# A change to a kernel

A Trainium2 kernel in Tile for eight cores. Each change is traced through the code before it is run; then its result is given, and at the end why.

## The inputs

From the reference program:

~~~python
kernel_name = 'mk_xattn_ffn_d1_seqx_r4_8d5bec'
~~~

The reference program's inputs, by name, type and shape, before any split over the cores:

~~~text
x: bfloat16 [64, 128, 256]
ctx_768: bfloat16 [64, 128, 192]
L0_xattn_Wq: bfloat16 [256, 1024]
L0_xattn_Wk: bfloat16 [192, 1024]
L0_xattn_Wv: bfloat16 [192, 1024]
L0_xattn_Wo: bfloat16 [1024, 256]
L0_xattn_bo: bfloat16 [256]
L0_xattn_q_down: bfloat16 [256, 32]
L0_xattn_q_up: bfloat16 [32, 1024]
L0_xattn_q_alpha: bfloat16 [1]
L0_xattn_k_down: bfloat16 [192, 32]
L0_xattn_k_up: bfloat16 [32, 1024]
L0_xattn_k_alpha: bfloat16 [1]
L0_xattn_v_down: bfloat16 [192, 32]
L0_xattn_v_up: bfloat16 [32, 1024]
L0_xattn_v_alpha: bfloat16 [1]
L0_xattn_o_down: bfloat16 [1024, 32]
L0_xattn_o_up: bfloat16 [32, 256]
L0_xattn_o_alpha: bfloat16 [1]
L0_xattn_Wk_ipa: bfloat16 [192, 1024]
L0_xattn_Wv_ipa: bfloat16 [192, 1024]
L0_ffn_w1: bfloat16 [1024, 256]
L0_ffn_conv_w: bfloat16 [1024, 1, 3]
L0_ffn_conv_b: bfloat16 [1024]
L0_ffn_w2: bfloat16 [256, 1024]
~~~

## The kernel

This version passes the check below.

~~~python
from contextlib import ExitStack
import concourse.bass as bass
import concourse.tile as tile
from concourse import mybir
from concourse.libnrt import PhysicalAddress
from concourse.kernels.custom_comms.operand import get_peer_info
F32 = mybir.dt.float32
BF = mybir.dt.bfloat16
FP16 = mybir.dt.float16
ALU = mybir.AluOpType
ACTF = mybir.ActivationFunctionType
AX = mybir.AxisListType
ET = mybir.EngineType
MAGIC = 12582912.0
SHIFT = 48.0
RANKS = 8
NODE = 128
def input_shard_spec():
    s = (("core_a", "core_b", "hbm"), None, None)
    return {"x": s, "ctx_768": s}
def _routes():
    phys_of = {PhysicalAddress.from_phys(p).to_logical(): p for p in range(NODE)}
    return phys_of
class Plan:
    def __init__(self):
        self.steps = {}
    def add(self, name, fn):
        self.steps[name] = fn
    def play(self, order, warm):
        todo = dict(self.steps)
        for name in order.split():
            if name.startswith("+"):
                warm(int(name[1:]))
            else:
                todo.pop(name)()
        assert not todo, todo
ORDER = """
ln0 ctx0 +2 fqa ctxL0 +1 fq10 lnz0 v001 k12 v100 v101 v011 ln1 k13 v111 fq11 k11 qa0 v010 zT0 D ctx1 qb0 k01 fq01 ikv1 ctxL1 ikv0 k02 k00 fq00 k03
v000 w11 x10 q03 lnz1 q00 q10 q12 x11 w13 zT1 q01 w15 q13 q11 w17 s0 k10 v110 w16 q02 foa s2 pv0 s1 fo6 fo0 pv1 s3 fo4 vw0 pv2 s4 ips0 t00 pv3 s5 fo2
ipn0 pv4 t01 s6 ipt0 vw2 s7 k20 k23 q23 k22 v201 v200 w10 q21 k21 w12 vw4 v210 pv5 vw6 q22 vwd q20 pv6 t10 s8 ips2 pv7 s9 ips1 v211 pv8 s10 t11 ipn1
s11 wo_0 ipn2 v310 v300 qa1 k30 k33 wo0 q32 c10 q30 v301 ipt1 ipt2 k32 wo_2 c20 w14 wo1 c30 k31 q33 q31 v311 tr0 ips3 pv9 cv00 c11 t20 pv10 s12 cv01
c21 wo_4 ipn3 s13 mxa0 pv11 ipt3 cv02 c31 t21 s14 pv12 cv03 wo2 tr1 mx0 pv13 s15 qb1 cv10 tr30 t30 cv11 c12 bc0 wo_6 cv12 mxa1 c13 w20 c22 vq0 pv14
w21 cv13 c32 pv15 mm0_ +3 tr2 +2 cv20 mx1 c23 gd tr31 mm0 cv21 c33 bc1 gs t31 mxa2 cv22 vq1 tr3 wo_7 cv23 c14 cv30 c24 mx2 mm1_ tr32 cv31 c34 mm1 bc2
+1 tr4 vq2 mxa3 +6 cv40 mx3 tr33 mm2_ cv41 mxa4 mm2 bc3 mx4 vq3 +4 tr34 +1 mm3 bc4 vq4 +4 mm4
"""
def kernel(tc, ins, outs):
    nc = tc.nc
    x, ctx = ins["x"], ins["ctx_768"]
    A = {k[len("L0_xattn_"):]: v for k, v in ins.items() if k.startswith("L0_xattn_")}
    w1, conv_w, conv_b, w2 = (ins["L0_ffn_" + n] for n in ("w1", "conv_w", "conv_b", "w2"))
    out_v = outs[0][:, :, :].rearrange("(r b) q d -> q r b d", r=RANKS)
    with (
        tc.tile_pool(name="const", bufs=1) as cp,
        tc.tile_pool(name="small", bufs=3) as sp,
        tc.tile_pool(name="work", bufs=2) as wp,
        tc.tile_pool(name="dram", bufs=1, space=bass.MemoryType.DRAM) as dp,
        tc.tile_pool(name="psA", bufs=2, space=bass.MemoryType.PSUM) as pa,
        tc.tile_pool(name="psB", bufs=4, space=bass.MemoryType.PSUM) as pb,
    ):
        early = ExitStack()
        ep = early.enter_context(tc.tile_pool(name="early", bufs=1))
        def const(shape, dt, name):
            return cp.tile(shape, dt, name=name)
        def scratch(shape, dt, name, tag=None):
            return ep.tile(shape, dt, name=name, tag=tag or name)
        x_sb = const([128, 8, 256], BF, "x_sb")
        c_sb = scratch([128, 8, 192], BF, "c_sb")
        wq_sb = scratch([128, 2, 1024], BF, "wq_sb")
        qd = scratch([128, 2, 32], BF, "qd")
        qu = scratch([32, 1024], BF, "qu")
        alq = const([32, 1], BF, "alq")
        alkv = const([128, 1], BF, "alkv")
        kvd1 = const([128, 128], BF, "kvd1")
        kvd2 = const([64, 128], BF, "kvd2")
        wk1 = const([128, 1024], BF, "wk1")
        wk2 = const([128, 1024], BF, "wk2")
        wv1 = const([128, 1024], BF, "wv1")
        wv2 = const([128, 1024], BF, "wv2")
        wki1 = scratch([128, 1024], BF, "wki1")
        wki2 = scratch([64, 1024], BF, "wki2")
        wvi1 = scratch([128, 1024], BF, "wvi1")
        wvi2 = scratch([64, 1024], BF, "wvi2")
        wo_sb = scratch([128, 8, 256], BF, "wo_sb")
        od = scratch([128, 8, 32], BF, "od")
        ou = scratch([32, 256], BF, "ou")
        alo = const([32, 1], BF, "alo")
        bo_b = const([128, 256], BF, "bo_b")
        w1_sb = scratch([128, 8, 256], BF, "w1_sb")
        w2_sb = scratch([128, 2, 1024], BF, "w2_sb")
        cw = const([128, 8, 3], BF, "cw")
        cb = const([128, 8], BF, "cb")
        ld = nc.sync.dma_start
        la = nc.scalar.dma_start
        ctx_v = ctx[:, :, :].rearrange("b q d -> q b d")
        x_v = x[:, :, :].rearrange("b q d -> q b d")
        lg = nc.gpsimd.dma_start
        ident = const([128, 128], BF, "ident")
        nc.gpsimd.memset(ident[:], 0.0)
        nc.gpsimd.affine_select(out=ident[:], in_=ident[:], compare_op=ALU.not_equal, fill=1.0,
                                base=0, pattern=[[-1, 128]], channel_multiplier=1)
        ld(out=c_sb[:, 0:4], in_=ctx_v[:, 0:4])
        la(out=x_sb[:, 0:4], in_=x_v[:, 0:4])
        for i, n in enumerate(("k", "v")):
            c0 = 64 + 32 * i
            ld(out=kvd1[:, c0:c0 + 32], in_=A[n + "_down"][0:128, :])
            la(out=kvd2[:, c0:c0 + 32], in_=A[n + "_down"][128:192, :])
        la(out=wk1[:], in_=A["Wk"][0:128, :])
        ld(out=wk2[0:64], in_=A["Wk"][128:192, :])
        ld(out=qd[:], in_=A["q_down"][:, :].rearrange("(k p) r -> p k r", p=128))
        la(out=qu[:], in_=A["q_up"][:, :])
        for i, n in enumerate(("k", "v")):
            c0 = 64 + 32 * i
            lg(out=alkv[c0:c0 + 32, :], in_=A[n + "_alpha"][:].partition_broadcast(32))
        lg(out=alq[:], in_=A["q_alpha"][:].partition_broadcast(32))
        la(out=wk2[64:96], in_=A["k_up"][:, :])
        ld(out=wq_sb[:], in_=A["Wq"][:, :].rearrange("(k p) n -> p k n", p=128))
        ld(out=wv1[:], in_=A["Wv"][0:128, :])
        ld(out=wv2[0:64], in_=A["Wv"][128:192, :])
        lg(out=wv2[96:128], in_=A["v_up"][:, :])
        ld(out=c_sb[:, 4:8], in_=ctx_v[:, 4:8])
        ld(out=x_sb[:, 4:8], in_=x_v[:, 4:8])
        ld(out=w1_sb[:], in_=w1[:, :].rearrange("(j p) d -> p j d", p=128))
        ld(out=wki1[:], in_=A["Wk_ipa"][0:128, :])
        ld(out=wki2[:], in_=A["Wk_ipa"][128:192, :])
        ld(out=wvi1[:], in_=A["Wv_ipa"][0:128, :])
        ld(out=wvi2[:], in_=A["Wv_ipa"][128:192, :])
        ld(out=wo_sb[:], in_=A["Wo"][:, :].rearrange("(t p) n -> p t n", p=128))
        ld(out=od[:], in_=A["o_down"][:, :].rearrange("(t p) r -> p t r", p=128))
        ld(out=ou[:], in_=A["o_up"][:, :])
        ld(out=alo[:], in_=A["o_alpha"][:].partition_broadcast(32))
        ld(out=bo_b[:], in_=A["bo"][:].partition_broadcast(128))
        ld(out=cw[:], in_=conv_w[:, :, :].rearrange("(j p) o k -> p j (o k)", p=128))
        ld(out=cb[:], in_=conv_b[:].rearrange("(j p) -> p j", p=128))
        ld(out=w2_sb[:], in_=w2[:, :].rearrange("(k p) n -> p k n", p=128))
        ones = const([128, 128], BF, "ones")
        onesf = const([128, 128], F32, "onesf")
        nhalf = const([128, 8], F32, "nhalf")
        nshift = const([128, 1], F32, "nshift")
        warm = const([128, 512], BF, "warm")
        nc.vector.memset(warm[:].bitcast(mybir.dt.uint32), 0)
        def keep_warm(n):
            p = pb.tile([128, 512], F32, name="pwarm", tag="B") if n else None
            for _ in range(n):
                nc.tensor.matmul(p[:], lhsT=warm[:, 0:128], rhs=warm[:], start=True, stop=True)
        nc.vector.memset(kvd1[:, 0:64], 0.0)
        nc.vector.memset(kvd2[:, 0:64], 0.0)
        nc.vector.memset(nhalf[:], -0.5)
        nc.vector.memset(nshift[:], -SHIFT)
        zT = const([128, 2, 1024], BF, "zT")
        cT1 = const([128, 8, 128], BF, "cT1")
        cT2 = const([128, 8, 128], BF, "cT2")
        cI1 = const([128, 8, 4], BF, "cI1")
        cI2 = const([64, 8, 4], BF, "cI2")
        V = const([128, 2, 2, 16, 65], BF, "V")
        Kbd = const([128, 8, 8, 8], BF, "Kbd")
        Vb = const([128, 8, 8, 8], BF, "Vb")
        VW = const([128, 4, 256], BF, "VW")
        PiT = const([128, 8, 128], BF, "PiT")
        x1 = const([128, 8, 256], F32, "x1")
        xqT = const([128, 2, 8, 130], BF, "xqT")
        res = const([128, 8, 256], BF, "res")
        ril = const([128, 8, 2, 2, 4], F32, "ril")
        vw_d = dp.tile([8, 8, 8, 256], BF, name="vw_d")
        nc.vector.memset(cT1[:, :, 124:128], 0.0)
        nc.vector.memset(cT2[0:64, :, 124:128], 0.0)
        nc.vector.memset(wk2[96:128], 0.0)
        nc.vector.memset(wv2[64:96], 0.0)
        vone = V[:, :, :, :, 64:65].rearrange("p s b h o -> p (s b) (h o)")
        nc.gpsimd.memset(vone, 1.0)
        nc.gpsimd.affine_select(out=vone, in_=vone, compare_op=ALU.is_ge, fill=0.0, base=123,
                                pattern=[[0, 4], [0, 16]], channel_multiplier=-1)
        nc.gpsimd.memset(Kbd[:].bitcast(mybir.dt.uint32), 0)
        nc.gpsimd.memset(Vb[:].bitcast(mybir.dt.uint32), 0)
        nc.gpsimd.memset(PiT[:].bitcast(mybir.dt.uint32), 0)
        nc.gpsimd.memset(xqT[:, :, :, 0:1], 0.0)
        nc.gpsimd.memset(xqT[:, :, :, 129:130], 0.0)
        nc.gpsimd.memset(ones[:], 1.0)
        nc.gpsimd.memset(onesf[:], 1.0)
        st1 = const([128, 8, 6], F32, "st1")
        mv1 = const([128, 8, 2], F32, "mv1")
        ve1 = const([128, 8], F32, "ve1")
        rs1 = const([128, 8], F32, "rs1")
        def ln1(g):
            bs = range(4 * g, 4 * g + 4)
            sl = slice(4 * g, 4 * g + 4)
            for b in bs:
                nc.vector.bn_stats(out=st1[:, b], in_=x_sb[:, b])
                nc.vector.bn_aggr(out=mv1[:, b], in_=st1[:, b])
            nc.vector.tensor_scalar_add(ve1[:, sl], mv1[:, sl, 1], 1e-5)
            nc.gpsimd.tensor_tensor(out=rs1[:, sl], in0=ve1[:, sl], in1=nhalf[:, sl], op=ALU.pow)
        zs = {}
        def ln1z(g):
            bs = range(4 * g, 4 * g + 4)
            z = wp.tile([128, 4, 256], BF, name="z")
            for i, b in enumerate(bs):
                nc.vector.tensor_scalar(out=z[:, i], in0=x_sb[:, b], scalar1=mv1[:, b, 0:1],
                                        scalar2=rs1[:, b:b + 1], op0=ALU.subtract, op1=ALU.mult)
            zs[g] = z
        def ln1t(g):
            z = zs[g]
            pt = pb.tile([128, 2, 4, 128], BF, name="pt", tag="B")
            for i in range(4):
                for k in range(2):
                    nc.tensor.transpose(pt[:, k, i, :], z[:, i, k * 128:(k + 1) * 128], ident[:])
            nc.vector.tensor_copy(zT[:, :, g * 512:(g + 1) * 512], pt[:].rearrange("p k b q -> p k (b q)"))
        def ctxT(g):
            sl = slice(4 * g, 4 * g + 4)
            pc = pb.tile([128, 2, 4, 128], BF, name="pc", tag="B")
            for i in range(4):
                b = 4 * g + i
                nc.tensor.transpose(pc[:, 0, i, :], c_sb[:, b, 0:128], ident[:])
                nc.tensor.transpose(pc[0:64, 1, i, :], c_sb[:, b, 128:192], ident[:])
            nc.vector.tensor_copy(cT1[:, sl, 0:124], pc[:, 0, :, 0:124])
            nc.scalar.copy(cT2[0:64, sl, 0:124], pc[0:64, 1, :, 0:124])
            nc.scalar.copy(cI1[:, sl, :], pc[:, 0, :, 124:128])
            nc.scalar.copy(cI2[:, sl, :], pc[0:64, 1, :, 124:128])
        def ctxL(g):
            sl = slice(4 * g, 4 * g + 4)
            pl = pb.tile([128, 512], F32, name="pl", tag="B")
            nc.tensor.matmul(pl[:], lhsT=kvd1[:], rhs=cT1[:, sl, :], start=True, stop=False)
            nc.tensor.matmul(pl[:], lhsT=kvd2[:], rhs=cT2[0:64, sl, :], start=False, stop=True)
            nc.vector.tensor_scalar(out=cT2[64:128, sl, :], in0=pl[64:128].rearrange("p (b q) -> p b q", b=4),
                                    scalar1=alkv[64:128, :], scalar2=1.0 / 32, op0=ALU.mult, op1=ALU.mult)
        wqe = const([128, 2, 1024], BF, "wqe")
        qdT = scratch([32, 256], BF, "qdT")
        def foldq_a():
            p = pb.tile([32, 256], BF, name="p_qd", tag="B")
            for k in range(2):
                nc.tensor.transpose(p[:, k * 128:(k + 1) * 128], qd[:, k, :], ident[:])
            nc.vector.tensor_scalar(out=qdT[:], in0=p[:], scalar1=alq[:], scalar2=1.0 / 32, op0=ALU.mult, op1=ALU.mult)
        def foldq_b(hf, k):
            pq = pb.tile([128, 512], F32, name="pq", tag="B")
            cs = slice(hf * 512, hf * 512 + 512)
            nc.tensor.matmul(pq[:], lhsT=qdT[:, k * 128:(k + 1) * 128], rhs=qu[:, cs], start=True, stop=False)
            nc.tensor.matmul(pq[:], lhsT=ident[:], rhs=wq_sb[:, k, cs], start=False, stop=True)
            (nc.vector.tensor_copy if k else nc.scalar.copy)(wqe[:, k, cs], pq[:])
        woe = const([128, 8, 256], BF, "woe")
        odT = scratch([32, 1024], BF, "odT")
        def foldo_a():
            p = pb.tile([32, 1024], BF, name="p_od", tag="B")
            for t in range(8):
                nc.tensor.transpose(p[:, t * 128:(t + 1) * 128], od[:, t, :], ident[:])
            nc.vector.tensor_scalar(out=odT[:], in0=p[:], scalar1=alo[:], scalar2=1.0 / 32, op0=ALU.mult, op1=ALU.mult)
        def foldo_b(t):
            pq = pb.tile([128, 2, 256], F32, name="po", tag="B")
            for i in range(2):
                nc.tensor.matmul(pq[:, i], lhsT=odT[:, (t + i) * 128:(t + i + 1) * 128], rhs=ou[:], start=True, stop=False)
                nc.tensor.matmul(pq[:, i], lhsT=ident[:], rhs=wo_sb[:, t + i], start=False, stop=True)
            nc.scalar.copy(woe[:, t:t + 2], pq[:])
        qks = {}
        def proj(g):
            ts = slice(g * 256, (g + 1) * 256)
            sl = slice(2 * g, 2 * g + 2)
            if g not in qks:
                qks[g] = (wp.tile([128, 8, 256], BF, name="qT"), wp.tile([128, 8, 256], BF, name="kT"))
            qT, kT = qks[g]
            def pk(tt):
                p = pb.tile([128, 2, 256], F32, name="pjk", tag="B")
                for i in range(2):
                    cs = slice((2 * tt + i) * 128, (2 * tt + i + 1) * 128)
                    nc.tensor.matmul(p[:, i], lhsT=wk1[:, cs], rhs=cT1[:, sl, :], start=True, stop=False)
                    nc.tensor.matmul(p[:, i], lhsT=wk2[:, cs], rhs=cT2[:, sl, :], start=False, stop=True)
                nc.vector.tensor_copy(kT[:, 2 * tt:2 * tt + 2], p[:])
            def pq(tt):
                p = pb.tile([128, 2, 256], F32, name="pjq", tag="B")
                for i in range(2):
                    cs = slice((2 * tt + i) * 128, (2 * tt + i + 1) * 128)
                    for k in range(2):
                        nc.tensor.matmul(p[:, i], lhsT=wqe[:, k, cs], rhs=zT[:, k, ts], start=k == 0, stop=k == 1)
                nc.scalar.copy(qT[:, 2 * tt:2 * tt + 2], p[:])
            def pv(i, hf):
                b = 2 * g + i
                cs = slice(hf * 512, hf * 512 + 512)
                p = pb.tile([128, 512], F32, name="pjv", tag="B")
                nc.tensor.matmul(p[:], lhsT=cT1[:, b, :], rhs=wv1[:, cs], start=True, stop=False)
                nc.tensor.matmul(p[:], lhsT=cT2[:, b, :], rhs=wv2[:, cs], start=False, stop=True)
                dst = V[:, g % 2, i, hf * 8:hf * 8 + 8, 0:64]
                (nc.scalar.copy if hf else nc.vector.tensor_copy)(dst, p[:].rearrange("p (h d) -> p h d", d=64))
            return pk, pq, pv
        def ipa_kv(which):
            w_1, w_2, dst = ((wki1, wki2, Kbd), (wvi1, wvi2, Vb))[which]
            p = pb.tile([128, 8, 8, 4], F32, name="pki", tag="B")
            for t in range(8):
                cs = slice(t * 128, (t + 1) * 128)
                nc.tensor.matmul(p[:, t], lhsT=w_1[:, cs], rhs=cI1[:], start=True, stop=False)
                nc.tensor.matmul(p[:, t], lhsT=w_2[:, cs], rhs=cI2[:], start=False, stop=True)
            nc.vector.tensor_copy(dst[0:64, :, :, 0:4], p[0:64])
            nc.vector.tensor_copy(dst[64:128, :, :, 4:8], p[64:128])
        vwt = {}
        def ipa_vw(t):
            if t == 0:
                vwt[0] = scratch([64, 8, 256], BF, "vws", "tmp4")
            vws = vwt[0]
            p = pb.tile([64, 2, 256], F32, name="pvw", tag="B")
            for i in range(2):
                nc.tensor.matmul(p[:, i], lhsT=Vb[:, t + i].rearrange("p b c -> p (b c)"), rhs=woe[:, t + i, :], start=True, stop=True)
            nc.scalar.copy(vws[:, t:t + 2], p[:])
        def vw_dma():
            vws = vwt[0]
            for b in range(8):
                (ld if b % 2 else la)(out=vw_d[b].rearrange("t c n -> c t n"), in_=vws[b * 8:(b + 1) * 8])
            vsrc = vw_d[:].rearrange("(g r) t c n -> r (t c) g n", r=2)
            for r in range(2):
                (ld if r else la)(out=VW[64 * r:64 * r + 64], in_=vsrc[r])
        pis = {}
        def ipa_s(g):
            qT = qks[g][0]
            p = pb.tile([128, 2, 8, 8], F32, name="psi", tag="B")
            for i in range(2):
                for t in range(8):
                    nc.tensor.matmul(p[:, i, t], lhsT=qT[:, t, i * 128:(i + 1) * 128], rhs=Kbd[:, t, 2 * g + i, :], start=True, stop=True)
            s4 = p[:].rearrange("p b t (h j) -> p (b t h) j", j=4)
            mx = sp.tile([128, 32], F32, name="imx")
            nc.vector.tensor_reduce(out=mx[:], in_=s4, axis=AX.X, op=ALU.max)
            sd = wp.tile([128, 32, 4], F32, name="isd")
            nc.vector.tensor_tensor(out=sd[:], in0=s4, in1=mx[:].unsqueeze(2).to_broadcast([128, 32, 4]), op=ALU.subtract)
            pe = wp.tile([128, 32, 4], F32, name="ipe")
            pis[g] = pe
            nc.scalar.activation(pe[:], sd[:], ACTF.Exp, scale=0.125)
        def ipa_n(g):
            pe = pis[g]
            sm = sp.tile([128, 32], F32, name="ism")
            nc.vector.tensor_reduce(out=sm[:], in_=pe[:], axis=AX.X, op=ALU.add)
            nc.vector.reciprocal(sm[:], sm[:])
            pi = wp.tile([128, 128], BF, name="ipi")
            nc.gpsimd.tensor_tensor(out=pi[:].rearrange("p (h j) -> p h j", j=4), in0=pe[:],
                                    in1=sm[:].unsqueeze(2).to_broadcast([128, 32, 4]), op=ALU.mult)
            pis[g] = pi
        def ipa_t(g):
            pi = pis[g]
            pt = pb.tile([128, 128], BF, name="pit", tag="B")
            nc.tensor.transpose(pt[:], pi[:], ident[:])
            for r in range(2):
                nc.vector.tensor_copy(PiT[64 * r:64 * r + 64, 2 * g + r, :], pt[64 * r:64 * r + 64])
        ots = {}
        def attn(g, safe=False):
            ons, ps = {}, {}
            def s_step(i, hf):
                qT, kT = qks[g]
                bs = slice(i * 128, (i + 1) * 128)
                st = pa.tile([128, 2, 4, 128], F32, name="st", tag="A")
                for ii in range(4):
                    t = hf * 4 + ii
                    for r in range(2):
                        rs = slice(64 * r, 64 * r + 64)
                        a, c = (qT, kT) if safe else (kT, qT)
                        nc.tensor.matmul(st[:, r, ii], lhsT=a[rs, t, bs], rhs=c[rs, t, bs], start=True, stop=True)
                P = wp.tile([128, 2, 4, 128], BF, name="P", bufs=3)
                ps[i, hf] = P
                if safe:
                    s8 = st[:].rearrange("p r i k -> p (r i) k")[:, :, 0:124]
                    m8 = sp.tile([128, 8], F32, name="m8")
                    nc.vector.tensor_reduce(out=m8[:], in_=s8, axis=AX.X, op=ALU.max)
                    sd = fp.tile([128, 8, 124], F32, name="sd8")
                    nc.vector.tensor_tensor(out=sd[:], in0=s8, in1=m8[:].unsqueeze(2).to_broadcast([128, 8, 124]), op=ALU.subtract)
                    Pn = fp.tile([128, 8, 128], BF, name="Pn")
                    nc.vector.memset(Pn[:, :, 124:128], 0.0)
                    nc.scalar.activation(Pn[:, :, 0:124], sd[:], ACTF.Exp, scale=0.125)
                    pt = pb.tile([128, 8, 128], BF, name="ptp", tag="B")
                    for h in range(8):
                        nc.tensor.transpose(pt[:, h], Pn[:, h], ident[:])
                    nc.vector.tensor_copy(P[:].rearrange("p r i q -> p (r i) q"), pt[:])
                else:
                    nc.scalar.activation(P[:], st[:], ACTF.Exp, bias=nshift[:], scale=0.125)
            def pv_step(i, hf):
                b = 2 * g + i
                P = ps[i, hf]
                if hf == 0:
                    ons[i] = wp.tile([128, 8, 2, 64], BF, name="On")
                On = ons[i]
                for q2 in range(2):
                    o = pb.tile([128, 2, 2, 65], F32, name="o", tag="B")
                    for r in range(2):
                        for ii in range(2):
                            t = hf * 4 + q2 * 2 + ii
                            nc.tensor.matmul(o[:, r, ii], lhsT=P[:, r, q2 * 2 + ii, :], rhs=V[:, g % 2, i, 2 * t + r, :], start=True, stop=True)
                    ri = ril[:, b, hf, :, 2 * q2:2 * q2 + 2]
                    nc.vector.reciprocal(ri, o[:, :, :, 64])
                    t0 = hf * 4 + q2 * 2
                    nc.vector.tensor_tensor(out=On[:, t0:t0 + 2].rearrange("p i r d -> p r i d"), in0=o[:, :, :, 0:64],
                                            in1=ri.unsqueeze(3).to_broadcast([128, 2, 2, 64]), op=ALU.mult)
            def t_step(i):
                On = ons[i]
                ot = pb.tile([128, 8, 128], BF, name="ot", tag="B")
                for t in range(8):
                    nc.tensor.transpose(ot[:, t], On[:, t].rearrange("p r d -> p (r d)"), ident[:])
                if i == 0:
                    ots[g] = wp.tile([128, 2, 8, 128], BF, name="OT")
                nc.scalar.copy(ots[g][:, i], ot[:])
            return s_step, pv_step, t_step
        ws1 = const([128, 1], F32, "ws1")
        ws2 = const([128, 1], F32, "ws2")
        W1 = const([128, 2, 8, 3, 128], BF, "W1")
        W2 = const([128, 8, 256], BF, "W2")
        qwp = {}
        def quant_a(src, key):
            part = const([128, 1], F32, "wpart%d" % key)
            qwp[key] = part
            flat = src[:].rearrange("p a b -> p (a b)")
            lt = scratch([128, 2048], BF, "wlt", "tmp4")
            nc.scalar.activation(lt[:], flat, ACTF.Abs, accum_out=part[:])
        def quant_b(src, dst, ws, key):
            part = qwp[key]
            flat = src[:].rearrange("p a b -> p (a b)")
            lt = scratch([128, 2048], BF, "wlt", "tmp4")
            p = pb.tile([128, 1], F32, name="pw", tag="B")
            nc.tensor.matmul(p[:], lhsT=onesf[:], rhs=part[:], start=True, stop=True)
            nc.vector.tensor_scalar(out=ws[:], in0=p[:], scalar1=1.0 / 262144, scalar2=1e-5, op0=ALU.mult, op1=ALU.max)
            th = sp.tile([128, 2], F32, name="wth")
            nc.vector.tensor_scalar(out=th[:, 0:1], in0=ws[:], scalar1=0.5, scalar2=None, op0=ALU.mult)
            nc.vector.tensor_scalar(out=th[:, 1:2], in0=ws[:], scalar1=-0.5, scalar2=None, op0=ALU.mult)
            nc.vector.tensor_scalar(out=lt[:], in0=flat, scalar1=th[:, 1:2], scalar2=None, op0=ALU.is_lt)
            gt = dst[:].rearrange("p a b -> p (a b)")
            nc.vector.tensor_scalar(out=gt, in0=flat, scalar1=th[:, 0:1], scalar2=None, op0=ALU.is_gt)
            nc.gpsimd.tensor_tensor(out=gt, in0=gt, in1=lt[:], op=ALU.subtract)
        D = scratch([128, 24, 128], BF, "D")
        def build_D():
            nc.gpsimd.tensor_tensor(out=D[:], in0=ident[:].unsqueeze(1).to_broadcast([128, 24, 128]),
                                    in1=cw[:].rearrange("p j k -> p (j k)").unsqueeze(2).to_broadcast([128, 24, 128]), op=ALU.mult)
        w1q = scratch([128, 8, 256], BF, "w1q")
        w2q = scratch([128, 2, 1024], BF, "w2q")
        def w1_step(j):
            for k in range(2):
                p = pb.tile([128, 3, 128], F32, name="pw1", tag="B")
                nc.tensor.matmul(p[:], lhsT=w1q[:, j, k * 128:(k + 1) * 128], rhs=D[:, 3 * j:3 * j + 3, :], start=True, stop=True)
                nc.scalar.copy(W1[:, k, j], p[:])
        def w2_step(jj):
            p = pb.tile([128, 4, 2, 128], BF, name="pw2", tag="B")
            for i in range(4):
                j = jj * 4 + i
                for k in range(2):
                    nc.tensor.transpose(p[:, i, k], w2q[:, k, j * 128:(j + 1) * 128], ident[:])
            nc.scalar.copy(W2[:, jj * 4:jj * 4 + 4], p[:].rearrange("p i k m -> p i (k m)"))
        st2 = const([128, 8, 6], F32, "st2")
        mv2 = const([128, 8, 2], F32, "mv2")
        sc2 = const([128, 8, 8], F32, "sc2")
        def f1(lo, n):
            bs = range(lo, lo + n)
            sl = slice(lo, lo + n)
            ve, rs, nb, am, s1, dq = (sc2[:, i, sl] for i in range(6))
            hold = {}
            def wo(i):
                b = lo + i
                if i == 0:
                    hold["y"] = pb.tile([128, n, 256], F32, name="py", tag="B")
                y = hold["y"]
                for t in range(8):
                    nc.tensor.matmul(y[:, i], lhsT=ots[b // 2][:, b % 2, t, :], rhs=woe[:, t, :], start=t == 0, stop=False)
                nc.tensor.matmul(y[:, i], lhsT=PiT[:, b, :], rhs=VW[:, b // 2, :], start=False, stop=True)
            def c1():
                y = hold["y"]
                nc.vector.tensor_tensor(out=x1[:, sl], in0=y[:], in1=x1[:, sl], op=ALU.add)
                for b in bs:
                    nc.vector.bn_stats(out=st2[:, b], in_=x1[:, b])
                    nc.vector.bn_aggr(out=mv2[:, b], in_=st2[:, b])
                nc.vector.tensor_scalar_add(ve, mv2[:, sl, 1], 1e-5)
                nc.gpsimd.tensor_tensor(out=rs, in0=ve, in1=nhalf[:, sl], op=ALU.pow)
            def c2():
                nc.vector.scalar_tensor_tensor(out=nb, in0=mv2[:, sl, 0], scalar=-1.0, in1=rs, op0=ALU.mult, op1=ALU.mult)
                z2 = wp.tile([128, n, 256], F32, name="z2")
                for i, b in enumerate(bs):
                    nc.scalar.activation(z2[:, i], x1[:, b], ACTF.Identity, bias=nb[:, i:i + 1], scale=rs[:, i:i + 1])
                hold["z2"] = z2
            def c3():
                z2 = hold["z2"]
                nc.vector.tensor_reduce(out=am, in_=z2[:], axis=AX.X, op=ALU.max, apply_absolute_value=True)
                nc.vector.tensor_scalar(out=am, in0=am, scalar1=1e-5, scalar2=None, op0=ALU.max)
                nc.vector.reciprocal(s1, am)
                nc.vector.tensor_scalar(out=s1, in0=s1, scalar1=127.0, scalar2=None, op0=ALU.mult)
                nc.vector.tensor_scalar(out=dq, in0=am, scalar1=ws1[:], scalar2=1.0 / 127, op0=ALU.mult, op1=ALU.mult)
                xq = wp.tile([128, n, 256], BF, name="xq")
                for i in range(n):
                    nc.vector.tensor_scalar(out=z2[:, i], in0=z2[:, i], scalar1=s1[:, i:i + 1], scalar2=MAGIC, op0=ALU.mult, op1=ALU.add)
                    nc.vector.tensor_scalar(out=xq[:, i], in0=z2[:, i], scalar1=MAGIC, scalar2=dq[:, i:i + 1], op0=ALU.subtract, op1=ALU.mult)
                hold["xq"] = xq
            def tr():
                xq = hold["xq"]
                pt = pb.tile([128, 2, n, 128], BF, name="ptx", tag="B")
                for i in range(n):
                    for k in range(2):
                        nc.tensor.transpose(pt[:, k, i, :], xq[:, i, k * 128:(k + 1) * 128], ident[:])
                nc.scalar.copy(xqT[:, :, sl, 1:129], pt[:])
            return wo, c1, c2, c3, tr
        yvs = {}
        def f2(lo, n):
            sl = slice(lo, lo + n)
            jn = 4 // n
            def conv(jj):
                if jj == 0:
                    yvs[lo] = wp.tile([128, 8, n * 128], BF, name="yv")
                yv = yvs[lo]
                h = pb.tile([128, jn, n * 128], F32, name="ph", tag="B")
                for i in range(jn):
                    m = 0
                    for k in range(2):
                        for tap in range(3):
                            nc.tensor.matmul(h[:, i], lhsT=W1[:, k, jj * jn + i, tap, :], rhs=xqT[:, k, sl, tap:tap + 128], start=m == 0, stop=m == 5)
                            m += 1
                for i in range(jn):
                    j = jj * jn + i
                    nc.scalar.activation(yv[:, j], h[:, i], ACTF.Silu, bias=cb[:, j:j + 1])
            return conv
        def f3(lo, n):
            w = n * 128
            sl = slice(lo, lo + n)
            s2, d2 = sc2[:, 6, sl], sc2[:, 7, sl]
            hold = {}
            def mx(part):
                yv = yvs[lo]
                if part == 0:
                    hold["m4"] = wp.tile([128, 4, w], BF, name="m4")
                m4 = hold["m4"]
                ay = wp.tile([128, 4, w], BF, name="ay")
                ys = yv[:, 4 * part:4 * part + 4]
                nc.vector.tensor_scalar(out=ay[:].bitcast(mybir.dt.uint16), in0=ys.bitcast(mybir.dt.uint16), scalar1=0x7FFF,
                                        scalar2=None, op0=ALU.bitwise_and)
                nc.vector.tensor_tensor(out=m4[:, 2 * part:2 * part + 2], in0=ay[:, 0:2], in1=ay[:, 2:4], op=ALU.max)
                if part:
                    nc.vector.tensor_tensor(out=m4[:, 0:2], in0=m4[:, 0:2], in1=m4[:, 2:4], op=ALU.max)
                    nc.vector.tensor_tensor(out=m4[:, 0], in0=m4[:, 0], in1=m4[:, 1], op=ALU.max)
            def tr():
                m4 = hold["m4"]
                pm = pb.tile([128, n, 128], BF, name="pm", tag="B")
                for i in range(n):
                    nc.tensor.transpose(pm[:, i], m4[:, 0, i * 128:(i + 1) * 128], ident[:])
                nc.vector.tensor_reduce(out=s2, in_=pm[:], axis=AX.X, op=ALU.max, apply_absolute_value=True)
                nc.vector.tensor_scalar(out=s2, in0=s2, scalar1=1e-5, scalar2=1.0 / 127, op0=ALU.max, op1=ALU.mult)
                s2b = sp.tile([128, n], BF, name="s2b")
                with nc.allow_low_precision("the same rounded scale is used to quantize and to dequantize"):
                    nc.vector.reciprocal(s2b[:], s2)
                dg = wp.tile([128, n, 128], BF, name="dg")
                nc.vector.tensor_tensor(out=dg[:], in0=ident[:].unsqueeze(1).to_broadcast([128, n, 128]),
                                        in1=s2b[:].unsqueeze(2).to_broadcast([128, n, 128]), op=ALU.mult)
                nc.vector.reciprocal(d2, s2b[:])
                nc.vector.tensor_scalar(out=d2, in0=d2, scalar1=ws2[:], scalar2=None, op0=ALU.mult)
                hold["dg"] = dg
            def bc():
                dg = hold["dg"]
                psb = pb.tile([128, w], F32, name="psb", tag="B")
                nc.tensor.matmul(psb[:], lhsT=ones[:], rhs=dg[:], start=True, stop=True)
                sb = wp.tile([128, w], BF, name="sb")
                nc.scalar.copy(sb[:], psb[:])
                hold["sb"] = sb
            def vq():
                yv, sb = yvs[lo], hold["sb"]
                v = wp.tile([128, 8, w], FP16, name="v", bufs=1)
                nc.vector.tensor_tensor(out=v[:], in0=yv[:], in1=sb[:].unsqueeze(1).to_broadcast([128, 8, w]), op=ALU.mult)
                nq = wp.tile([128, 8, w], BF, name="nq")
                nc.vector.tensor_scalar(out=nq[:], in0=v[:], scalar1=MAGIC, scalar2=MAGIC, op0=ALU.add, op1=ALU.subtract)
                hold["nq"] = nq
            def mm(i):
                nq = hold["nq"]
                b = lo + i
                p = pb.tile([128, 256], F32, name="pf", tag="B")
                for j in range(8):
                    nc.tensor.matmul(p[:], lhsT=nq[:, j, i * 128:(i + 1) * 128], rhs=W2[:, j, :], start=j == 0, stop=j == 7)
                nc.vector.scalar_tensor_tensor(out=res[:, b], in0=p[:], scalar=d2[:, i:i + 1], in1=x1[:, b], op0=ALU.mult, op1=ALU.add)
            return mx, tr, bc, vq, mm
        def x1_init(h):
            for b in (2 * h, 2 * h + 1):
                nc.gpsimd.tensor_tensor(out=x1[:, 2 * b:2 * b + 2], in0=x_sb[:, 2 * b:2 * b + 2],
                                        in1=bo_b[:].unsqueeze(1).to_broadcast([128, 2, 256]), op=ALU.add)
        mine = cp.tile([128, 1], F32, name="mine")
        every = cp.tile([128, 8, 1], F32, name="every")
        flag = cp.tile([128, 1], mybir.dt.int32, name="flag")
        def guard():
            rl = ril[:].rearrange("p b h r i -> p (b h r i)")
            lim = cp.tile([128, 2], F32, name="lim")
            okp = cp.tile([128, 1], F32, name="okp")
            nc.vector.tensor_reduce(out=lim[:, 0:1], in_=rl, axis=AX.X, op=ALU.max)
            nc.vector.tensor_reduce(out=lim[:, 1:2], in_=rl, axis=AX.X, op=ALU.min)
            nc.vector.tensor_scalar(out=okp[:], in0=lim[:, 0:1], scalar1=1e30, scalar2=None, op0=ALU.is_le)
            nc.vector.scalar_tensor_tensor(out=okp[:], in0=lim[:, 1:2], scalar=1e-30, in1=okp[:], op0=ALU.is_ge, op1=ALU.mult)
            return okp
        def guard_sum(okp):
            p = pb.tile([128, 1], F32, name="pok", tag="B")
            nc.tensor.matmul(p[:], lhsT=onesf[:], rhs=okp[:], start=True, stop=True)
            nc.vector.tensor_scalar(out=mine[:], in0=p[:], scalar1=127.5, scalar2=None, op0=ALU.is_lt)
        plan = Plan()
        def add(prio, name, fn, path, deps=(), slot=None, at=0.0):
            plan.add(name, fn)
        with tc.manual_schedule(engines={ET.PE, ET.Activation, ET.DVE, ET.Pool}):
            keep_warm(9)
            B1, A1 = ("B", 1), ("A", 1)
            for h in range(2):
                p0 = 0 if h == 0 else 15
                at = 4.3 if h == 0 else 9.5
                add(p0, f"ctx{h}", lambda h=h: ctxT(h), [("P", 0.8), ("D", 0.33), ("A|", 0.6)], slot=B1, at=at)
                add(p0, f"ctxL{h}", lambda h=h: ctxL(h), [("P", 0.55), ("D", 0.66)], [f"ctx{h}"], B1)
                add(p0 + 1, f"ln{h}", lambda h=h: ln1(h), [("D", 1.8), ("G", 1.0)], at=at)
                add(p0 + 1, f"lnz{h}", lambda h=h: ln1z(h), [("D", 1.05)], [f"ln{h}"])
                add(p0 + 1, f"zT{h}", lambda h=h: ln1t(h), [("P", 0.55), ("D", 0.6)], [f"lnz{h}"], B1)
            add(1, "fqa", foldq_a, [("P", 0.2), ("D", 0.26)], [], B1, at=6.0)
            fq = []
            for hf in range(2):
                for k in range(2):
                    n = f"fq{hf}{k}"
                    fq.append(n)
                    add(2 + hf, n, lambda hf=hf, k=k: foldq_b(hf, k), [("P", 0.6), ("D" if k else "A", 0.55)], ["fqa"], B1, at=8.0)
            for which in range(2):
                add(12 + which, f"ikv{which}", lambda w=which: ipa_kv(w), [("P", 2.0), ("D", 0.5)], ["ctx0", "ctx1"], B1, at=10.0)
            add(16, "foa", foldo_a, [("P", 0.4), ("D", 0.5)], [], B1, at=13.0)
            fo = []
            for t in range(0, 8, 2):
                fo.append(f"fo{t}")
                add(17, f"fo{t}", lambda t=t: foldo_b(t), [("P", 0.95), ("A", 0.48)], ["foa"], B1)
            vw = []
            for t in range(0, 8, 2):
                vw.append(f"vw{t}")
                add(18, f"vw{t}", lambda t=t: ipa_vw(t), [("P", 0.27), ("A", 0.48)], [f"fo{t}", "ikv1", "qb0"] + ([f"vw{t - 2}"] if t else []), B1)
            add(18, "vwd", vw_dma, [("V", 6.5)], vw)
            add(11, "qa0", lambda: quant_a(w1_sb, 0), [("A", 1.9)], [], at=13.0)
            add(13, "qb0", lambda: quant_b(w1_sb, w1q, ws1, 0), [("P", 0.2), ("D", 1.8), ("G", 4.1)], ["qa0"], B1)
            w1s = []
            for j in range(8):
                w1s.append(f"w1{j}")
                add(22, f"w1{j}", lambda j=j: w1_step(j), [("P", 0.4), ("A", 0.74)], ["qb0", "D"], ("B", 2), at=16.0)
            add(23, "qa1", lambda: quant_a(w2_sb, 1), [("A", 1.9)], ["vwd"], at=18.0)
            add(24, "qb1", lambda: quant_b(w2_sb, w2q, ws2, 1), [("P", 0.1), ("D", 1.5), ("G", 4.1)], ["qa1", "vwd"] + w1s, B1)
            w2s = []
            for jj in range(2):
                w2s.append(f"w2{jj}")
                add(30, f"w2{jj}", lambda jj=jj: w2_step(jj), [("P", 0.6), ("A", 0.9)], ["qb1"], B1)
            def A_prio(g):
                return 5 + 20 * g
            def F_prio(g):
                return 5 + 20 * (g + 1.6)
            for g in range(4):
                ap = A_prio(g)
                h = g // 2
                pk, pq, pv = (None,) * 3
                free = [f"t{g - 2}1", f"ips{g - 2}"] if g > 1 else []
                def mk(kind, *a, g=g):
                    return lambda: proj(g)[kind](*a)
                qn, kn, vn = [], [], []
                for tt in range(4):
                    kn.append(f"k{g}{tt}")
                    qn.append(f"q{g}{tt}")
                    add(ap, kn[-1], mk(0, tt), [("P", 0.54), ("D", 0.6)], [f"ctxL{h}"] + free, B1)
                    add(ap, qn[-1], mk(1, tt), [("P", 0.54), ("A", 0.48)], [f"zT{h}"] + fq[:2 if tt < 2 else 4] + free, B1)
                for i in range(2):
                    for hf in range(2):
                        vn.append(f"v{g}{i}{hf}")
                        add(ap + 1, vn[-1], mk(2, i, hf), [("P", 0.54), ("A" if hf else "D", 0.55)], [f"ctxL{h}"] + free, B1)
                s_step, pv_step, t_step = attn(g)
                u = 0
                for i in range(2):
                    for hf in range(2):
                        q2 = [x for tt in (2 * hf, 2 * hf + 1) for x in (kn[tt], qn[tt])]
                        gu = 4 * g + 2 * i + hf
                        fr = [f"pv{gu - 3}"] if gu >= 3 else []
                        add(ap + 2, f"s{gu}", lambda i=i, hf=hf, f=s_step: f(i, hf), [("P", 0.32), ("A", 1.0)], q2 + fr, A1)
                        fr = [f"t{(gu // 2 - 2) // 2}{(gu // 2 - 2) % 2}"] if hf == 0 and gu >= 4 else []
                        prev = [f"pv{gu - 1}"] if gu else []
                        add(ap + 2, f"pv{gu}", lambda i=i, hf=hf, f=pv_step: f(i, hf), [("P", 0.32), ("D", 1.1)], [f"s{gu}", f"v{g}{i}{hf}"] + fr + prev, ("B", 2))
                    fr = [f"wo{g - 2}"] if g > 1 else []
                    add(ap + 2, f"t{g}{i}", lambda i=i, f=t_step: f(i), [("P", 0.5), ("A", 0.9)], [f"pv{4 * g + 2 * i + 1}"] + ([f"t{g}0"] if i else []) + fr, B1)
                add(ap + 3, f"ips{g}", lambda g=g: ipa_s(g), [("P", 0.6), ("D", 0.55), ("A", 0.2)], qn + ["ikv0"] + ([f"ipt{g - 2}"] if g > 1 else []), B1)
                add(ap + 3, f"ipn{g}", lambda g=g: ipa_n(g), [("D", 0.6), ("G", 0.4)], [f"ips{g}"])
                add(ap + 3, f"ipt{g}", lambda g=g: ipa_t(g), [("P", 0.08), ("D", 0.3)], [f"ipn{g}"], B1)
            hold_ok = {}
            def g0():
                hold_ok[0] = guard()
            add(200, "gd", g0, [("D", 0.7)], ["pv15"])
            add(200, "gs", lambda: guard_sum(hold_ok[0]), [("P", 0.1), ("D", 0.1)], ["gd"], B1)
            units = [(0, 2), (2, 2), (4, 2), (6, 1), (7, 1)]
            ends = []
            for u, (lo, n) in enumerate(units):
                g = lo // 2
                fp_ = F_prio(u if u < 4 else 4)
                wo, c1, c2, c3, tr = f1(lo, n)
                conv = f2(lo, n)
                mx, tr3, bc, vq, mm = f3(lo, n)
                for i in range(n):
                    nm = f"wo{g}" if i == n - 1 and lo < 6 else f"wo_{lo + i}"
                    add(fp_, nm, lambda i=i, f=wo: f(i), [("P", 1.2)], [f"t{g}{(lo + i) % 2}", f"ipt{g}", "vwd"] + fo + ([f"wo_{lo}"] if i else []), B1 if i == 0 else None, at=32.0)
                last = nm
                add(fp_, f"c1{u}", c1, [("D", 0.4 + 0.8 * n), ("G", 0.4 + 0.12 * n)], [last, f"x1{lo // 4}"])
                add(fp_, f"c2{u}", c2, [("D", 0.08), ("A", 0.5 * n)], [f"c1{u}"])
                add(fp_, f"c3{u}", c3, [("D", 0.75 + 0.93 * n)], [f"c2{u}", "qb0"])
                add(fp_, f"tr{u}", tr, [("P", 0.13 * n), ("A", 0.25 * n)], [f"c3{u}"], B1)
                nj = 8 // (4 // n)
                cn = []
                for jj in range(nj):
                    cn.append(f"cv{u}{jj}")
                    fr = [f"vq{u - 2}"] if u > 1 else []
                    add(fp_ + 1, cn[-1], lambda jj=jj, f=conv: f(jj), [("P", 1.6), ("A", 0.72 if n == 2 else 1.0)],
                        [f"tr{u}"] + w1s + fr + ([cn[-2]] if jj else []), B1)
                add(fp_ + 2, f"mxa{u}", lambda f=mx: f(0), [("D", 0.1 + 0.3 * n)], cn[:nj // 2] + ([f"tr3{u - 2}"] if u > 1 else []))
                add(fp_ + 2, f"mx{u}", lambda f=mx: f(1), [("D", 0.2 + 0.5 * n)], cn + [f"mxa{u}"])
                add(fp_ + 2, f"tr3{u}", tr3, [("P", 0.08 * n), ("D", 1.0 + 0.2 * n)], [f"mx{u}"], B1)
                add(fp_ + 2, f"bc{u}", bc, [("P", 0.07 * n), ("A", 0.15 * n)], [f"tr3{u}"], B1)
                add(fp_ + 2, f"vq{u}", vq, [("D", 0.9 * n)], [f"bc{u}"] + ([f"mm{u - 2}"] if u > 1 else []))
                for i in range(n):
                    nm = f"mm{u}" if i == n - 1 else f"mm{u}_"
                    add(fp_ + 2, nm, lambda i=i, f=mm: f(i), [("P", 1.05), ("D", 0.4)], [f"vq{u}"] + w2s + ([f"mm{u}_"] if i else []), B1)
            add(14, "D", build_D, [("G", 5.3)], ["ln0", "ln1"], at=13.0)
            for h in range(2):
                add(40, f"x1{h}", lambda h=h: x1_init(h), [("G", 2.3)], ["D", "qb0"], at=14.0)
            plan.play(ORDER, keep_warm)
        early.close()
        late = ExitStack()
        fp = late.enter_context(tc.tile_pool(name="late", bufs=1, reuse_waits="tile"))
        recv = fp.tile([128, 7, 8, 256], BF, name="recv")
        phys_of = _routes()
        def gather(chunks, flags):
            sems = len(chunks) + (1 if flags else 0)
            shared = [recv[:]] + ([every[:]] if flags else [])
            with tc.collective(replica_groups=[list(range(RANKS))], shared_outs=shared, sems=sems) as cc:
                if flags:
                    cc.remote_dma_broadcast_einops(every[:], mine[:], remote_sem=cc.sems[-1], repeat="R p f -> S p R f")
                    cc.wait_inc(cc.sems[-1], 16, acquire=[every[:]])
                for ci, (lo, hi) in enumerate(chunks):
                    for arm in tc.SwitchCoreId([ET.Pool, ET.SP], n=NODE):
                        rank = arm.logical % RANKS
                        base = arm.logical - rank
                        root = PhysicalAddress.from_phys(phys_of[base])
                        if rank:
                            pi = get_peer_info(arm.pa, root)
                            cc.remote_dma(recv[:, rank - 1, lo:hi, :], res[:, lo:hi, :], remote_sem=cc.sems[ci],
                                          pid=pi.peer_pid, routing_id=pi.peer_routing_id, dma_engine_mask=pi.peer_dma_mask)
                        else:
                            nc.sync.dma_start(out=out_v[:, 0, lo:hi], in_=res[:, lo:hi])
                            total = 0
                            for r in range(1, RANKS):
                                src = PhysicalAddress.from_phys(phys_of[base + r])
                                total += get_peer_info(src, root).peer_dma_mask.bit_count()
                            if ci == 0:
                                cc.wait_entry_barrier(synchronizes=[recv[:]])
                            cc.wait_inc(cc.sems[ci], total, acquire=[recv[:]])
                            for i in range(lo, hi):
                                nc.sync.dma_start(out=out_v[:, 1:8, i], in_=recv[:, :, i])
        gather([(0, 4), (4, 6), (6, 7), (7, 8)], True)
        with nc.allow_low_precision("0 or 1"):
            nc.vector.tensor_reduce(out=flag[:], in_=every[:, :, 0], axis=AX.X, op=ALU.max)
        unsafe = nc.values_load(flag[0:1, 0:1], min_val=0, max_val=1)
        with tc.If(unsafe > 0):
            for h in range(2):
                x1_init(h)
            qks.clear()
            for g in range(4):
                pk, pq, pv = proj(g)
                for tt in range(4):
                    pk(tt)
                    pq(tt)
                for i in range(2):
                    for hf in range(2):
                        pv(i, hf)
                s_step, pv_step, t_step = attn(g, safe=True)
                for i in range(2):
                    for hf in range(2):
                        s_step(i, hf)
                        pv_step(i, hf)
                    t_step(i)
                wo, c1, c2, c3, tr = f1(2 * g, 2)
                wo(0)
                wo(1)
                for f in (c1, c2, c3, tr):
                    f()
                conv = f2(2 * g, 2)
                for jj in range(4):
                    conv(jj)
                mx, tr3, bc, vq, mm = f3(2 * g, 2)
                mx(0)
                mx(1)
                for f in (tr3, bc, vq):
                    f()
                mm(0)
                mm(1)
            gather([(0, 8)], False)
        late.close()
~~~

## The check

Each version is built for the chip and then run in the instruction-level simulator with its race detector on. The run must end, and the outputs must be finite and agree with the reference within bounds. A version can fail by a data race, a semaphore race, a deadlock, NaN or inf, wrong values, a read of memory that it has not written, or a refusal by the build. The simulator fills memory that was never written with NaN and refuses most reads of bytes that still belong to an earlier tile. Tile gives a tile its slot at its first write; tiles of one tag take their slots in the order in which the code first writes them, while other ready work may be reordered; a deadlock over slots is found when the kernel is built. The race detector takes semaphore waits and drains, with what follows from them, as order. Queue order serves between TensorE's matmuls and transposes, except in the row-tile case below; on another engine it does not order a compute instruction's write after an earlier compute instruction's read, whatever the distance. It also counts as data races, when nothing orders them, two engines on one PSUM bank and 32-partition quadrant, reads included; two matmuls from different row tiles of one tiling mode into one bank and quadrant; and two Pool instructions in which different Q7 cores both read or both write the same 16 partitions, the cores being counted from each operand's start partition. A wait on an engine's compute instruction covers its earlier compute instructions. Most reads of SBUF or PSUM bytes last written under another tensor's name are refused, padding included.

## Change 1, to the kernel above

~~~diff
--- before.py
+++ after.py
@@ -12,7 +12,7 @@
 AX = mybir.AxisListType
 ET = mybir.EngineType
 MAGIC = 12582912.0
-SHIFT = 48.0
+SHIFT = 400.0
 RANKS = 8
 NODE = 128
 def input_shard_spec():
~~~

### Trace

1. One hunk: `SHIFT = 48.0` becomes `SHIFT = 400.0`. It reaches the device through `nc.vector.memset(nshift[:], -SHIFT)`, a [128, 1] fp32 const. Its reader is the unsafe-free Exp in `s_step`, with `bias=nshift[:], scale=0.125`. No shape, tag, bank, semaphore or index changes.

2. Legality: -400.0 is an ordinary fp32 value. The bias is still a per-partition pointer operand, which the Trainium skill's ScalarE page allows. `nshift` is written on all 128 partitions before Exp reads it. No bytes are added to any pool.

3. Numbers in the fast path. The instruction forms `0.125*s - 400` and takes Exp. The smallest fp32 subnormal is about exp(-103), so P is nonzero only where `0.125*s` exceeds roughly 297. The former shift of 48 worked with `guard`, whose sums had to lie between 1e-30 and 1e30. A sum l of at most 1e30 bounds each term: `0.125*s <= 48 + 69 = 117`. If the passing run used the fast path, then, even at that bound, the new exponent is -283 and P is exactly 0. Inputs are normalised x against a context projection, so scores that large are not expected either.

4. First trip, g=0, i=0, hf=0: P [128, 2, 4, 128] is all zero. `pv_step` multiplies it with V, including the ones column, so `o[:, r, ii, 64]` is 0. `nc.vector.reciprocal(ri, o[:, :, :, 64])` computes 1/0 = inf into `ril`. The following multiply forms `0 * inf`, a NaN, into `On`. A middle trip, pv8, and the last, pv15, do the same for their blocks: the bias is one constant for all heads.

5. Propagation: NaN goes through `t_step` into `OT`, through `wo` into `y`, then `x1`, `z2`, `xqT`, `yv`, `v`, `nq` and `res`. `PiT` and `VW` are finite, `PiT` because the IPA softmax subtracts its own maximum. The sum in `y` is still NaN.

6. Does the guard close this? `lim[:, 0:1]` is inf, `is_le 1e30` gives 0. `lim[:, 1:2]` is inf, `is_ge 1e-30` gives 1, times 0 gives 0. The matmul with `onesf` sums 128 zeros, 0 < 127.5 sets `mine` to 1. The max over `every` gives `flag` = 1 on each rank, so `tc.If(unsafe > 0)` is taken everywhere.

7. Would the fallback repair the outputs? `x1_init` rewrites `x1` from `x_sb` and `bo_b`, both const. `proj` rebuilds qT and kT from const weights, and `V` keeps its ones column. With `safe=True` the row maximum `m8` is subtracted, so each sum is at least 1. `Pn[:, :, 124:128]` is zeroed, and the transpose gives P in the key-by-query layout. The NaN in `xqT` columns 1 to 128 is overwritten by `tr`; edge columns 0 and 129 stay zero. `res` is rewritten for all 8 b, and `gather([(0, 8)], False)` overwrites every output slice. The final values therefore look correct.

8. Does the newly executed branch lack order? Its tiles are ordinary pool tiles, whose semaphores come from Tile. The `recv` rewrite is behind a fresh collective, whose root calls `cc.wait_entry_barrier(synchronizes=[recv[:]])`. `early` tiles are not read in the branch: `wqe`, `woe`, `W1` and `W2` are const. No race is visible in these lines.

9. What remains is the path before the branch. The guard only reads `ril` after the reciprocals; it does not prevent inf or NaN being made. They reach `res`, and the first gather stores that NaN in `out_v` before the fallback overwrites it. The final-output test would be satisfied by step 7, whereas an instruction-level finiteness test stops at the first reciprocal or at the multiply that reads its result. The printed lines do not settle which the simulator applies.

10. Weighing: inf from `reciprocal` in pv0 is certain and earliest; NaN in `On` comes next. Possible faults in the fallback come later and none was found. The forecast is that non-finite values are met on the way at the first `pv_step`. The main doubt is that, if intermediates may be non-finite, the guard and the safe branch would carry the version through with correct outputs.

Verdict before the run: it produces NaN or inf (chance of passing: 42 in 100).

### Result

The version produced NaN or inf.

~~~text
concourse.bass_interp.WorkerFailure: Worker process crashed during simulation: 1 (exit code 1), 2 (exit code 1), 3 (exit code 1), 4 (exit code 1), 5 (exit code 1), 6 (exit code 1), 7 (exit code 1), 8 (exit code 1)
Worker 1 raised bass_rust.NonfiniteError: ril_201 has 32768 nonfinite elements, 100%
(The other workers' errors are in this exception's `raised`, and on stderr.)
~~~

## Why change 1 failed

Another version passed the same check. Against the failing version (the hunks that bear on the fault; one other is left out):

~~~diff
--- before.py
+++ after.py
@@ -12,7 +12,8 @@
 AX = mybir.AxisListType
 ET = mybir.EngineType
 MAGIC = 12582912.0
-SHIFT = 400.0
+SHIFT = 60.0
+PAD = 2.0 ** -30
 RANKS = 8
 NODE = 128
 def input_shard_spec():
@@ -167,7 +168,7 @@
         nc.vector.memset(wv2[64:96], 0.0)
         vone = V[:, :, :, :, 64:65].rearrange("p s b h o -> p (s b) (h o)")
         nc.gpsimd.memset(vone, 1.0)
-        nc.gpsimd.affine_select(out=vone, in_=vone, compare_op=ALU.is_ge, fill=0.0, base=123,
+        nc.gpsimd.affine_select(out=vone, in_=vone, compare_op=ALU.is_ge, fill=PAD, base=123,
                                 pattern=[[0, 4], [0, 16]], channel_multiplier=-1)
         nc.gpsimd.memset(Kbd[:].bitcast(mybir.dt.uint32), 0)
         nc.gpsimd.memset(Vb[:].bitcast(mybir.dt.uint32), 0)
~~~

With `SHIFT = 400.0`, `nshift` holds -400 and the fast path computes exp(0.125·s - 400). fp32 Exp is nonzero only when 0.125·s exceeds about 297. The message shows that it does not, so `P` is all zero and each column `o[:, :, :, 64]`, the sum over the ones column of `V`, is 0. `nc.vector.reciprocal(ri, o[:, :, :, 64])` then writes 1/0 = inf into `ril`, the tensor the message names. It reports 100%, and its count of 32768, twice the 16384 elements of `ril` as printed ([128, 8, 2, 2, 4]), is that of `ri` broadcast to [128, 2, 2, 64] in the multiply after the reciprocal. It does not name the instruction at which the check fired.

`SHIFT = 60.0` removes the underflow and is the cure. `fill=PAD` adds a floor. The four padded keys have zero scores, so each gives exp(-60), about 8.8e-27, times 2^-30. Together they give about 3.3e-35, so the sum is never 0. The reciprocal stays finite near 3e34, still above the guard's 1e30, so a real underflow is still sent to the safe branch. With 400 the pad alone would not help, because exp(-400) is 0.

The deciding rule, that a non-finite intermediate ends the run when a VectorE instruction reads it as fp32, comes from the message and its count. On a chip the guard would by the code set `flag` and the safe branch would rewrite every output (not run), so only the checker objects.

The trace in hindsight. The forecast was right, by the real cause. Steps 3 and 4 decided it: exponents too low for fp32, `P` exactly 0, the sum 0, and inf from the reciprocal into `ril`. Recounted: 400 - 103 = 297, and 117 - 400 = -283. The doubt left open in step 9, whether a non-finite intermediate is fatal although the safe branch repairs the output, is settled: here it is, and the message names `ril`. The stop does not come "at the first reciprocal": the message gives no instruction, but its count of 32768 is that of the broadcast `ri` which the multiply after the reciprocal reads. The repaired outputs of step 7 were never reached.

To carry over. When a constant subtracted before Exp grows, compute the largest exponent left and ask whether a sum that is later inverted can be 0. A guard and fallback after the reciprocal do not satisfy a simulator that refuses non-finite intermediates.
